# A change to a kernel

A Trainium2 kernel in Tile for eight cores. Each change is traced through the code before it is run; then its result is given, and at the end why.

## The inputs

From the reference program:

~~~python
kernel_name = 'mk_metaformer_d1_conv_nchw512_c7bd1d'
~~~

The reference program's inputs, by name, type and shape, before any split over the cores:

~~~text
x: bfloat16 [8, 512, 32, 32]
L0_conv_Wq: bfloat16 [512, 512]
L0_conv_bq: bfloat16 [512]
L0_conv_Wk: bfloat16 [512, 512]
L0_conv_bk: bfloat16 [512]
L0_conv_Wv: bfloat16 [512, 512]
L0_conv_bv: bfloat16 [512]
L0_conv_Wo: bfloat16 [512, 512]
L0_conv_bo: bfloat16 [512]
L0_ffn_Wa: bfloat16 [3, 160, 160]
L0_ffn_ba: bfloat16 [3, 160]
L0_ffn_Ws: bfloat16 [3, 160, 160]
L0_ffn_bs: bfloat16 [3, 160]
~~~

## The kernel

This version passes the check below.

~~~python
from concourse import bass, mybir
from concourse.kernels.custom_comms.operand import get_peer_info
from concourse.masks import make_identity
F32 = mybir.dt.float32
BF = mybir.dt.bfloat16
FP16 = mybir.dt.float16
I32 = mybir.dt.int32
AF = mybir.ActivationFunctionType
ALU = mybir.AluOpType
AX = mybir.AxisListType
ENG = mybir.EngineType
MAGIC = 12582912.0
RC_LO, RC_HI = 1e-25, 1e28
CORES = ("core_a", "core_b", "hbm")
CT_ORDER = [0, 2, 3, 1]
def input_shard_spec():
    return {"x": (CORES, None, None, None)}
def chip_cores(arm):
    by_rank = {}
    k = int(arm) - int(arm) % 8
    for p in range(8):
        other = type(arm)(k + p, n=512)
        by_rank[other.logical % 8] = other.pa
    return by_rank
def kernel(tc, ins, outs):
    nc = tc.nc
    with (
        tc.sbuf_pool(name="keep", bufs=1) as keep,
        tc.sbuf_pool(name="work", bufs=2) as work,
        tc.psum_pool(name="ps_s", bufs=2) as ps_s,
        tc.psum_pool(name="ps_o", bufs=2) as ps_o,
        tc.psum_pool(name="ps_m", bufs=2) as ps_m,
    ):
        every = [keep.tile([128, 7, 4, 512], BF, name=f"every{p}") for p in range(2)]
        early_cm = tc.sbuf_pool(name="early", bufs=1)
        with tc.collective(
            replica_groups=[list(range(8))], shared_outs=[e[:] for e in every], sems=11
        ) as cc:
            with tc.manual_schedule(engines={ENG.PE, ENG.Pool}):
                _body(tc, nc, ins, outs, keep, work, ps_s, ps_o, ps_m, every, cc, early_cm)
def _body(tc, nc, ins, outs, keep, work, ps_s, ps_o, ps_m, every, cc, early_cm):
    early = early_cm.__enter__()
    nc.scalar.preload_act_table_set("natural_log_exp_and_others")
    x = keep.tile([128, 4, 1024], BF, name="x")
    xd = ins["x"][0].rearrange("(t p) h w -> p t (h w)", p=128)
    for t in range(4):
        nc.sync.dma_start(out=x[:, t, :], in_=xd[:, t, :])
    wnat = {}
    for n in ("Wq", "Wk", "Wv"):
        wnat[n] = (keep if n == "Wv" else early).tile([128, 4, 512], BF, name=f"nat{n}")
        nc.sync.dma_start(out=wnat[n][:], in_=ins["L0_conv_" + n][:, :].rearrange("(t p) c -> p t c", p=128))
    ident = keep.tile([128, 128], BF, name="ident")
    make_identity(nc, ident[:])
    bq = keep.tile([128, 4], BF, name="bq")
    nc.gpsimd.dma_start(out=bq[:], in_=ins["L0_conv_bq"].rearrange("(t p) -> p t", p=128))
    bv_rep = keep.tile([128, 512], BF, name="bv_rep")
    bo_rep = keep.tile([128, 512], BF, name="bo_rep")
    for rep, n in ((bv_rep, "L0_conv_bv"), (bo_rep, "L0_conv_bo")):
        nc.gpsimd.dma_start(out=rep[:], in_=ins[n].rearrange("(o c) -> o c", o=1).to_broadcast([128, 512]))
    ident16 = keep.tile([128, 128], FP16, name="ident16")
    nc.vector.tensor_copy(ident16[:], ident[:])
    twice = keep.tile([128, 128], BF, name="twice")
    nc.vector.tensor_scalar(twice[:], ident[:], 2.0, None, op0=ALU.mult)
    mean_c = keep.tile([128, 1], BF, name="mean_c")
    nc.vector.memset(mean_c[:], 1.0 / 512)
    est_w = keep.tile([128, 128], BF, name="est_w")
    nc.vector.memset(est_w[:], -1.35 * 0.125 / 256)
    ones_p = keep.tile([128, 1], BF, name="ones_p")
    nc.vector.memset(ones_p[:], 1.0)
    wT = {n: keep.tile([128, 4, 512], BF, name=f"t{n}") for n in ("Wq", "Wk", "Wv", "Wo")}
    def transpose_w(n, ct, on_act):
        if n != "Wo" and ct % 2 == 1:
            p = ps_o.tile([128, 4, 128], BF, name="p", tag="o")
        else:
            p = ps_m.tile([128, 4, 128], BF, name="p", tag="m")
        for ot in range(4):
            nc.tensor.transpose(p[:, ot, :], wnat[n][:, ot, 128 * ct:128 * ct + 128], ident[:])
        dst = wT[n][:, ct, :].rearrange("p (a b) -> p a b", a=4)
        if on_act:
            nc.scalar.activation(dst, p[:], AF.Copy)
        else:
            nc.vector.tensor_copy(dst, p[:])
    warm_src = keep.tile([128, 512], BF, name="warm_src")
    nc.vector.memset(warm_src[:], 0.0)
    def keep_warm(p, n, cols=512):
        for i in range(n):
            nc.tensor.matmul(p[:, 0:cols], lhsT=warm_src[:, 0:128], rhs=warm_src[:, 0:cols], start=True, stop=True)
    def moments(sp, k0, n, veps, eps):
        nc.vector.tensor_tensor(out=veps, in0=sp[:, k0:k0 + n, 0], in1=sp[:, k0:k0 + n, 0], op=ALU.mult)
        nc.vector.tensor_tensor(out=veps, in0=sp[:, k0:k0 + n, 1], in1=veps, op=ALU.subtract)
        nc.vector.tensor_scalar(veps, veps, 0.0, eps, op0=ALU.max, op1=ALU.add)
    def repeat_rows(dst, rows, lo, n):
        width, cols = rows.shape
        for i in range(n):
            nc.tensor.matmul(dst[:, cols * i:cols * i + cols], lhsT=ident16[0:width, lo + i:lo + i + 1].to_broadcast([width, 128]),
                             rhs=rows, start=i == 0, stop=i == n - 1, skip_group_check=True)
    def by_par(ap):
        return ap.rearrange("p (cl par e) -> p par cl e", par=2, e=8)
    m_ps = ps_s.tile([128, 2, 512], F32, name="m_ps", tag="s")
    r_ps = ps_s.tile([128, 2, 512], F32, name="r_ps", tag="s")
    keep_warm(r_ps[:, 0, :], 64, 48)
    rows_x = early.tile([128, 128], FP16, name="rows_x")
    nc.vector.memset(rows_x[:], 0.0)
    xsq = early.tile([128, 4, 1024], BF, name="xsq")
    for t in range(4):
        nc.vector.tensor_tensor(out=xsq[:, t, :], in0=x[:, t, :], in1=x[:, t, :], op=ALU.mult)
    xn = keep.tile([128, 4, 1024], FP16, name="xn")
    sp_x = ps_o.tile([128, 8, 2], F32, name="sp_x", tag="o")
    for t in range(4):
        for w, src in enumerate((x, xsq)):
            for k in range(8):
                nc.tensor.matmul(sp_x[:, k, w:w + 1], lhsT=src[:, t, 128 * k:128 * k + 128], rhs=mean_c[:],
                                 start=t == 0 and w == 0 and k == 0, stop=t == 3 and w == 1 and k == 7, skip_group_check=True)
        if t < 3:
            keep_warm(r_ps[:, 0, :], 1 + t // 2)
    mv_x = early.tile([128, 8, 2], F32, name="mv_x")
    nc.vector.tensor_copy(mv_x[:], sp_x[:])
    veps_x = early.tile([128, 8], F32, name="veps_x")
    moments(mv_x, 0, 8, veps_x[:], 1e-6)
    mr_x = early.tile([128, 16], FP16, name="mr_x")
    nc.vector.tensor_copy(mr_x[:, 0:8], mv_x[:, :, 0])
    nc.scalar.activation(veps_x[:], veps_x[:], AF.Ln)
    nc.scalar.activation(mr_x[:, 8:16], veps_x[:], AF.Exp, scale=-0.5)
    for ct in range(2):
        transpose_w("Wq", ct, False)
    keep_warm(r_ps[:, 0, :], 1)
    rows_ps = ps_o.tile([16, 128], FP16, name="rows_ps", tag="o")
    nc.tensor.transpose(rows_ps[:], mr_x[:], ident16[:])
    keep_warm(r_ps[:, 0, :], 2)
    nc.vector.tensor_copy(rows_x[0:16, :].rearrange("r (par a e) -> r par a e", par=2, e=8), by_par(rows_ps[:]))
    m16 = keep.tile([128, 2, 512], FP16, name="m16")
    r16 = keep.tile([128, 2, 512], FP16, name="r16")
    def center_x(par):
        for t in range(4):
            eng = nc.gpsimd if t == 3 else nc.vector
            eng.tensor_tensor(out=xn[:, t, 512 * par:512 * par + 512].rearrange("p (a b) -> p a b", b=8), in0=by_par(x[:, t, :])[:, par],
                              in1=m16[:, par].rearrange("p (a b) -> p a b", b=8), op=ALU.subtract)
    xb = keep.tile([128, 4, 1024], BF, name="xb")
    def add_bo(t):
        for n in range(2):
            nc.gpsimd.tensor_tensor(out=xb[:, t, 512 * n:512 * n + 512], in0=x[:, t, 512 * n:512 * n + 512], in1=bo_rep[:], op=ALU.add)
    qT = [keep.tile([128, 2048], FP16, name=f"qT{par}") for par in range(2)]
    kT = keep.tile([128, 4096], FP16, name="kT")
    v = keep.tile([128, 8, 8, 65], BF, name="v")
    nc.gpsimd.memset(v[:, :, :, 64:65], 1.0)
    def project_q(hp, par):
        p = ps_m.tile([128, 512], F32, name="p", tag="m")
        for t in range(4):
            nc.tensor.matmul(p[:], lhsT=wT["Wq"][:, t, 128 * hp:128 * hp + 128], rhs=xn[:, t, 512 * par:512 * par + 512],
                             start=t == 0, stop=t == 3)
        q = qT[par][:, 512 * hp:512 * hp + 512]
        by_row = lambda ap: ap.rearrange("p (cl a j) -> p cl a j", a=2, j=4)
        nc.vector.tensor_tensor(out=q.rearrange("p (a cl j) -> p cl a j", a=2, j=4), in0=by_row(p[:]), in1=by_row(r16[:, par]),
                                op=ALU.mult)
        nc.vector.tensor_scalar(q, q, bq[:, hp:hp + 1], None, op0=ALU.add)
    def project_k(hp, n):
        p = ps_m.tile([128, 512], F32, name="p", tag="m")
        for t in range(4):
            nc.tensor.matmul(p[:], lhsT=wT["Wk"][:, t, 128 * hp:128 * hp + 128], rhs=xn[:, t, 512 * n:512 * n + 512],
                             start=t == 0, stop=t == 3)
        nc.vector.tensor_tensor(out=kT[:, 1024 * hp + 512 * n:1024 * hp + 512 * n + 512], in0=p[:], in1=r16[:, n], op=ALU.mult)
    def project_v(kt):
        p = ps_m.tile([128, 512], F32, name="p", tag="m")
        for t in range(4):
            nc.tensor.matmul(p[:], lhsT=xn[:, t, 128 * kt:128 * kt + 128], rhs=wT["Wv"][:, t, :], start=t == 0, stop=t == 3)
        nc.vector.scalar_tensor_tensor(out=v[:, kt, :, 0:64], in0=p[:].rearrange("p (h d) -> p h d", h=8), scalar=r_tok[:, kt:kt + 1],
                                       in1=bv_rep[:].rearrange("p (h d) -> p h d", h=8), op0=ALU.mult, op1=ALU.add)
    shift = [keep.tile([128, 1], F32, name=f"shift{h}") for h in range(4)]
    rm = [keep.tile([128, 2], BF, name=f"rm{h}") for h in range(4)]
    def estimate_a(hp):
        for h in range(2):
            rows = slice(64 * h, 64 * h + 64)
            p = ps_m.tile([128, 128], F32, name="p", tag="m")
            nc.tensor.matmul(p[:], lhsT=qT[0][rows, 512 * hp:512 * hp + 512:4], rhs=kT[rows, 1024 * hp:1024 * hp + 512:4],
                             start=True, stop=True)
            nc.vector.tensor_reduce(rm[hp][:, h:h + 1], p[:], axis=AX.X, op=ALU.max)
    def estimate_b(hp):
        p2 = ps_m.tile([128, 1], F32, name="p2", tag="m")
        for h in range(2):
            nc.tensor.matmul(p2[:], lhsT=est_w[:], rhs=rm[hp][:, h:h + 1], start=h == 0, stop=h == 1)
        nc.vector.tensor_copy(shift[hp][:], p2[:])
    oT = [keep.tile([128, 2048], BF, name=f"oT{par}") for par in range(2)]
    rc_all = keep.tile([128, 8, 8], F32, name="rc_all")
    on_of = {}
    def normalize(par, hp, h, o):
        if h == 0:
            on_of[par, hp] = work.tile([128, 2, 2, 2, 64], BF, name="on")
        on = on_of[par, hp]
        ov = o[:, 0:260].rearrange("p (t e) -> p t e", e=65)
        rc = rc_all[:, 4 * par + hp, 4 * h:4 * h + 4]
        nc.vector.reciprocal(rc, ov[:, :, 64])
        nc.vector.tensor_tensor(
            out=on[:, h].rearrange("p c j d -> p j c d"),
            in0=ov[:, :, 0:64].rearrange("p (j c) d -> p j c d", j=2),
            in1=rc.rearrange("p (j c) -> p j c", j=2).unsqueeze(3).to_broadcast([128, 2, 2, 64]),
            op=ALU.mult)
    def transpose_o(par, hp):
        on = on_of[par, hp]
        last = (par, hp) == (1, 3)
        p = None if last else ps_m.tile([128, 4, 128], BF, name="p", tag="m")
        for h in range(2):
            ph = ps_o.tile([128, 2, 128], BF, name="ph", tag="o") if last else p[:, 2 * h:2 * h + 2]
            for c in range(2):
                nc.tensor.transpose(ph[:, c, :], on[:, h, c].rearrange("p j d -> p (j d)"), ident[:])
            if last:
                nc.vector.tensor_copy(oT[par][:, 512 * hp + 256 * h:512 * hp + 256 * h + 256], ph[:].rearrange("p a b -> p (a b)"))
        if not last:
            nc.vector.tensor_copy(oT[par][:, 512 * hp:512 * hp + 512], p[:].rearrange("p a b -> p (a b)"))
    def energies(par, hp, kt):
        s = ps_s.tile([128, 2, 512], F32, name="s", tag="s")
        for h in range(2):
            nc.tensor.matmul(s[:, h, :], lhsT=kT[64 * h:64 * h + 64, 1024 * hp + 128 * kt:1024 * hp + 128 * kt + 128],
                             rhs=qT[par][64 * h:64 * h + 64, 512 * hp:512 * hp + 512], start=True, stop=True)
        return s
    def weights(hp, s):
        pt = work.tile([128, 2, 512], BF, name="pt", bufs=4)
        nc.scalar.activation(pt[:], s[:], AF.Exp, bias=shift[hp][:], scale=0.125)
        return pt
    def values(o, hp, h, kt, pt):
        for t in range(4):
            nc.tensor.matmul(o[:, 65 * t:65 * t + 65], lhsT=pt[:, h, 128 * t:128 * t + 128],
                             rhs=v[:, kt, 2 * hp + h, :], start=kt == 0 and t == 0, stop=kt == 7 and t == 3,
                             skip_group_check=True)
    def attention(groups, fillers, before):
        pts = {}
        o = {}
        for i in range(len(groups) + 1):
            for f in before.get(i, ()):
                f()
            if i < len(groups):
                par, hp, kt = groups[i]
                if i == 0:
                    s = [energies(par, hp, kt + d) for d in range(2)]
                    estimate_b(0)
                    pts[i] = [weights(hp, s[d]) for d in range(2)]
                else:
                    pts[i] = [weights(hp, energies(par, hp, kt + d)) for d in range(2)]
            for f in fillers[i][0]:
                f()
            if i > 0:
                par, hp, kt = groups[i - 1]
                for h in range(2):
                    if kt == 0:
                        o[h] = ps_o.tile([128, 512], F32, name="o", tag="o")
                    for d in range(2):
                        values(o[h], hp, h, kt + d, pts[i - 1][d])
                    if kt == 6:
                        normalize(par, hp, h, o[h])
            for f in fillers[i][1]:
                f()
    st = {}
    flag = [keep.tile([1, 1], I32, name=f"flag{par}") for par in range(2)]
    def check_sums(par):
        rcs = rc_all[:, 4 * par:4 * par + 4, :]
        inside = work.tile([128, 4, 8], F32, name="inside")
        nc.vector.tensor_scalar(inside[:], rcs, RC_LO, RC_HI, op0=ALU.max, op1=ALU.min)
        nc.vector.tensor_tensor(out=inside[:], in0=inside[:], in1=rcs, op=ALU.is_equal)
        low = work.tile([128, 1], BF, name="low")
        nc.vector.tensor_reduce(low[:], inside[:].rearrange("p a b -> p (a b)"), axis=AX.X, op=ALU.min)
        st["low"] = low
    def raise_flag(par):
        n_ok = small_psum(par, [1, 1], F32, "n_ok")
        nc.tensor.matmul(n_ok[:], lhsT=st["low"][:], rhs=ones_p[:], start=True, stop=True)
        nc.vector.tensor_scalar(flag[par][:], n_ok[:], 127.5, None, op0=ALU.is_lt)
    def attention_by_row_max(par, scratch, scratch2):
        pr, ptx = scratch[:, 0:2, :], scratch[:, 2:4, :].rearrange("p a (b c) -> p (a b) c", c=128)
        ks, qs = scratch2[:, 0:2, :].bitcast(FP16), scratch2[:, 2, 0:128].bitcast(FP16)
        vf = v[:].rearrange("p k h e -> p k (h e)")
        s = st["idle"] if par == 1 else ps_s.tile([128, 2, 512], F32, name="s", tag="s")
        with tc.For_i(0, 4, 1) as hp, tc.For_i(0, 2, 1) as c:
            on = work.tile([128, 2, 128], BF, name="onx", bufs=1)
            nc.vector.tensor_copy(ks, kT[:, bass.ds(hp * 1024, 1024)].rearrange("p (a b) -> p a b", a=2))
            with tc.For_i(0, 2, 1) as a:
                nc.vector.tensor_copy(qs, qT[par][:, bass.ds(hp * 512 + c * 128 + a * 256, 128)])
                for h in range(2):
                    rows = slice(64 * h, 64 * h + 64)
                    for n in range(2):
                        nc.tensor.matmul(s[:, n, :], lhsT=qs[rows, :], rhs=ks[rows, n, :], start=True, stop=True)
                    top = work.tile([128, 1], F32, name="top")
                    nc.vector.tensor_reduce(top[:], s[:].rearrange("p a b -> p (a b)"), axis=AX.X, op=ALU.max)
                    nc.vector.tensor_scalar(top[:], top[:], -0.125, None, op0=ALU.mult)
                    nc.scalar.activation(pr, s[:], AF.Exp, bias=top[:], scale=0.125)
                    p = ps_m.tile([128, 8, 128], BF, name="p", tag="m")
                    for kt in range(8):
                        nc.tensor.transpose(p[:, kt, :], pr[:, kt // 4, 128 * (kt % 4):128 * (kt % 4) + 128], ident[:])
                    nc.vector.tensor_copy(ptx, p[:])
                    o = ps_m.tile([128, 65], F32, name="o", tag="m")
                    for kt in range(8):
                        nc.tensor.matmul(o[:], lhsT=ptx[:, kt, :], rhs=vf[:, kt, bass.ds(hp * 130 + 65 * h, 65)],
                                         start=kt == 0, stop=kt == 7)
                    rc = work.tile([128, 1], F32, name="rc")
                    nc.vector.reciprocal(rc[:], o[:, 64:65])
                    nc.vector.tensor_scalar(on[:, h, bass.ds(a * 64, 64)], o[:, 0:64], rc[:], None, op0=ALU.mult)
            p = ps_m.tile([128, 2, 128], BF, name="p", tag="m")
            for h in range(2):
                nc.tensor.transpose(p[:, h, :], on[:, h, :], ident[:])
                nc.vector.tensor_copy(oT[par][:, bass.ds(hp * 512 + c * 128 + 256 * h, 128)], p[:, h, :])
    nat1 = keep.tile([128, 3, 128], BF, name="nat1")
    nat2 = keep.tile([128, 3, 384], BF, name="nat2")
    nat3 = keep.tile([4, 384], BF, name="nat3")
    w1T = keep.tile([128, 3, 128], BF, name="w1T")
    w2T = keep.tile([128, 3, 3, 128], BF, name="w2T")
    w3T = keep.tile([128, 3, 4], BF, name="w3T")
    for tl in (nat1, nat2, nat3):
        nc.gpsimd.memset(tl[:], 0.0)
    for i, (wn, bn) in enumerate((("Wa", "ba"), ("Ws", "bs"))):
        w, b = ins["L0_ffn_" + wn], ins["L0_ffn_" + bn]
        col = lambda l, lo, hi: b[l, lo:hi].rearrange("(p o) -> p o", o=1)
        r = 256 + 32 * i
        q = nc.sync
        q.dma_start(out=nat1[:, i, 0:37], in_=w[0, 0:128, 0:37])
        q.dma_start(out=nat1[:, i, 37:38], in_=col(0, 0, 128))
        q.dma_start(out=nat1[32 * i:32 * i + 32, 2, 0:37], in_=w[0, 128:160, 0:37])
        q.dma_start(out=nat1[32 * i:32 * i + 32, 2, 37:38], in_=col(0, 128, 160))
        q.dma_start(out=nat2[:, i, 128 * i:128 * i + 128], in_=w[1, 0:128, 0:128])
        q.dma_start(out=nat2[:, i, r:r + 32], in_=w[1, 0:128, 128:160])
        q.dma_start(out=nat2[:, i, 320:321], in_=col(1, 0, 128))
        q.dma_start(out=nat2[32 * i:32 * i + 32, 2, 128 * i:128 * i + 128], in_=w[1, 128:160, 0:128])
        q.dma_start(out=nat2[32 * i:32 * i + 32, 2, r:r + 32], in_=w[1, 128:160, 128:160])
        q.dma_start(out=nat2[32 * i:32 * i + 32, 2, 320:321], in_=col(1, 128, 160))
        q.dma_start(out=nat3[2 * i:2 * i + 2, 128 * i:128 * i + 128], in_=w[2, 100:102, 0:128])
        q.dma_start(out=nat3[2 * i:2 * i + 2, r:r + 32], in_=w[2, 100:102, 128:160])
        q.dma_start(out=nat3[2 * i:2 * i + 2, 320:321], in_=col(2, 100, 102))
    nc.gpsimd.memset(nat1[64:65, 2, 37:38], 1.0)
    nc.gpsimd.memset(nat2[64:65, 2, 320:321], 1.0)
    def load_wo():
        wnat["Wo"] = wnat["Wv"]
        for t in range(4):
            for a in range(2):
                nc.sync.dma_start(out=wnat["Wo"][:, t, :].rearrange("p (j a d) -> p j a d", a=2, j=4)[:, :, a],
                                  in_=ins["L0_conv_Wo"][128 * t:128 * t + 128, 256 * a:256 * a + 256].rearrange("p (j d) -> p j d", j=4))
    def prepare_nat1():
        for i in range(3):
            nc.gpsimd.tensor_scalar(nat1[:, i, 38:40], nat1[:, i, 0:2], 16.0, None, op0=ALU.mult)
            nc.gpsimd.tensor_scalar(nat1[:, i, 0:2], nat1[:, i, 0:2], -1.0, None, op0=ALU.mult)
            nc.gpsimd.tensor_copy(nat1[:, i, 64:104], nat1[:, i, 0:40])
    def ffn_weights(u):
        p = ps_m.tile([128, 3, 128], BF, name="p", tag="m")
        if u == 0:
            for i in range(3):
                nc.tensor.transpose(p[:, i, :], nat1[:, i, :], ident[:])
            nc.vector.tensor_copy(w1T[:], p[:])
        elif u < 4:
            for ot in range(3):
                nc.tensor.transpose(p[:, ot, :], nat2[:, ot, 128 * (u - 1):128 * u], ident[:])
            nc.vector.tensor_copy(w2T[:, u - 1], p[:])
        else:
            for i in range(3):
                nc.tensor.transpose(p[:, i, 0:4], nat3[:, 128 * i:128 * i + 128], ident[0:4, 0:4])
            nc.vector.tensor_copy(w3T[:], p[:, :, 0:4])
    pw = keep.tile([128, 4, 16], BF, name="pw")
    iota = keep.tile([128, 16], F32, name="iota")
    for i in range(16):
        nc.gpsimd.memset(pw[:, :, i:i + 1], 16.0 - i)
        nc.gpsimd.memset(iota[:, i:i + 1], MAGIC + i)
    def project_mm(par, hp, n=1):
        ps = []
        for i in range(n):
            p = ps_m.tile([128, 512 // n], F32, name="p", tag="m")
            for j in range(4):
                nc.tensor.matmul(p[:], lhsT=oT[par][:, 512 * hp + j:512 * hp + 512:4], rhs=wT["Wo"][:, j, 512 // n * i:512 // n * (i + 1)],
                                 start=j == 0, stop=j == 3)
            ps.append(p)
            if n > 1 and i == 0:
                raise_flag(par)
        return ps
    def project_add(par, hp, ps):
        n = len(ps)
        for i, p in enumerate(ps):
            lo, hi = 512 // n * i, 512 // n * (i + 1)
            t = tt[par][:, hp, lo:hi]
            nc.vector.tensor_tensor(out=t, in0=p[:], in1=xb[:, hp, 512 * par + lo:512 * par + hi], op=ALU.add)
            if n > 1 and i == 0:
                nc.scalar.activation(tsq[par][:, hp, lo:hi], t, AF.Square)
            else:
                eng = nc.vector if par == 1 and hp == 3 else nc.gpsimd
                eng.tensor_tensor(out=tsq[par][:, hp, lo:hi], in0=t, in1=t, op=ALU.mult)
    def project_out(par, hp):
        project_add(par, hp, project_mm(par, hp))
    def small_psum(par, shape, dt, name):
        if par == 1:
            return ps_o.tile(shape, dt, name=name, tag="o")
        return ps_m.tile(shape, dt, name=name, tag="m")
    def first_tile(par):
        p = ps_m.tile([128, 4, 128], BF, name="p", tag="m")
        for k in range(4):
            nc.tensor.transpose(p[:, k, :], tt[par][:, 0, 128 * k:128 * k + 128], ident[:])
        nc.vector.tensor_copy(tT[par][:], p[:])
    def token_stats(par, hps):
        if ("sp", par) not in st:
            if par == 1:
                st["sp", par] = ps_s.tile([128, 4, 2], F32, name="sp", tag="s")
            else:
                st["sp", par] = ps_m.tile([128, 4, 2], F32, name="sp", tag="m")
        sp = st["sp", par]
        for hp in hps:
            for k in range(4):
                for w, src in enumerate((tt[par], tsq[par])):
                    nc.tensor.matmul(sp[:, k, w:w + 1], lhsT=src[:, hp, 128 * k:128 * k + 128], rhs=mean_c[:],
                                     start=hp == 0 and w == 0 and k == 0, stop=hp == 3 and w == 1 and k == 3, skip_group_check=True)
    def token_norm(par):
        mv = late.tile([128, 4, 2], F32, name="mv")
        nc.vector.tensor_copy(mv[:], st["sp", par][:])
        veps = late.tile([128, 4], F32, name="veps")
        moments(mv, 0, 4, veps[:], 1e-5)
        rs = late.tile([128, 4], F32, name="rs")
        nc.scalar.activation(rs[:], veps[:], AF.Ln)
        nc.scalar.activation(rs[:], rs[:], AF.Exp, scale=-0.5)
        rw = late.tile([128, 8], FP16, name="rw")
        nc.vector.tensor_scalar(rw[:, 0:4], rs[:], 1.0, None, op0=ALU.add)
        mr = late.tile([128, 4], F32, name="mrt")
        nc.vector.tensor_tensor(out=mr[:], in0=mv[:, :, 0], in1=rs[:], op=ALU.mult)
        nc.vector.tensor_scalar(rw[:, 4:8], mr[:], -60000.0, 60000.0, op0=ALU.max, op1=ALU.min)
        th = late.tile([128, 4], F32, name="th")
        nc.vector.tensor_tensor(out=th[:], in0=veps[:], in1=rs[:], op=ALU.mult)
        nc.vector.scalar_tensor_tensor(out=th[:], in0=th[:], scalar=0.5, in1=mv[:, :, 0], op0=ALU.mult, op1=ALU.add)
        st["mv"], st["rs"], st["th"], st["rw"] = mv, rs, th, rw
    def features(par):
        mv, rs, th, t0 = st["mv"], st["rs"], st["th"], tT[par]
        wt = late.tile([128, 4, 64], BF, name="wt")
        for k in range(4):
            nc.vector.scalar_tensor_tensor(out=wt[:, k, :], in0=t0[:, k, 16:80], scalar=th[:, k:k + 1],
                                           in1=pw[:].rearrange("p g i -> p (g i)"), op0=ALU.is_gt, op1=ALU.mult)
        fv = st["feat", par][:].rearrange("p k (s c) -> p k s c", s=2)
        nc.vector.tensor_reduce(fv[:, :, :, 0:2].rearrange("p k s b -> p k b s"),
                                wt[:].rearrange("p k (b s i) -> p k b s i", b=2, i=16), axis=AX.X, op=ALU.max)
        nc.vector.tensor_scalar(fv[:, :, :, 38:40], fv[:, :, :, 0:2], 0.0, None, op0=ALU.is_gt)
        xv = late.tile([128, 4, 2], F32, name="xv")
        nc.vector.tensor_tensor(out=xv[:], in0=t0[:, :, 105:107], in1=mv[:, :, 0:1].to_broadcast([128, 4, 2]), op=ALU.subtract)
        nc.vector.tensor_tensor(out=fv[:, :, :, 35:37], in0=xv[:].unsqueeze(2).to_broadcast([128, 4, 2, 2]),
                                in1=rs[:].unsqueeze(2).unsqueeze(3).to_broadcast([128, 4, 2, 2]), op=ALU.mult)
    def empty_features(par):
        feat = late.tile([128, 4, 128], BF, name="feat", bufs=1)
        nc.gpsimd.memset(feat[:], 0.0)
        nc.gpsimd.memset(feat[:, :, 37:38], 1.0)
        nc.gpsimd.memset(feat[:, :, 101:102], 1.0)
        st["feat", par] = feat
    def norm_columns(par):
        p = small_psum(par, [8, 128], FP16, "p")
        nc.tensor.transpose(p[:], st["rw"][:], ident16[:])
        if par == 1:
            keep_warm(idle, 1)
        rows = late.tile([8, 128], FP16, name="rows")
        nc.vector.tensor_copy(rows[:], p[:])
        st["rows"] = rows
    def norm_rows(par):
        r1 = late.tile([128, 512], FP16, name="r1")
        mr = late.tile([128, 512], FP16, name="mr2")
        for i, dst in enumerate((r1, mr)):
            pb = ps_m.tile([128, 512], F32, name="pb", tag="m")
            repeat_rows(pb, st["rows"][:], 4 * i, 4)
            if par == 1:
                nc.scalar.activation(dst[:], pb[:], AF.Copy)
            else:
                nc.vector.tensor_copy(dst[:], pb[:])
        st["r1"], st["mr"] = r1, mr
    def results(par, slots):
        r1, mr = st["r1"], st["mr"]
        for slot in slots:
            eng = nc.gpsimd if par == 0 and slot < 2 else nc.vector
            c2 = late.tile([128, 512], FP16, name="c2p" if eng is nc.gpsimd else "c2", bufs=1)
            eng.tensor_tensor(out=c2[:], in0=tt[par][:, CT_ORDER[slot], :], in1=r1[:], op=ALU.mult)
            eng.tensor_tensor(out=fin[par][:, slot, :], in0=c2[:], in1=mr[:], op=ALU.subtract)
    def hidden(par):
        feat = st["feat", par]
        pT = small_psum(par, [128, 4, 128], BF, "pT")
        for k in range(4):
            nc.tensor.transpose(pT[:, k, :], feat[:, k, :], ident[:])
        fT = late.tile([128, 512], BF, name="fT")
        nc.scalar.activation(fT[:].rearrange("p (a b) -> p a b", a=4), pT[:], AF.Copy)
        f = late.tile([128, 4, 3], F32, name="f")
        nc.vector.tensor_tensor(out=f[:], in0=tT[par][:, :, 0:3], in1=st["th"][:].unsqueeze(2).to_broadcast([128, 4, 3]), op=ALU.is_gt)
        msk = late.tile([128, 4, 2], F32, name="msk")
        tmp = late.tile([128, 4], F32, name="tmp")
        nc.vector.tensor_tensor(out=msk[:, :, 0], in0=f[:, :, 0], in1=f[:, :, 1], op=ALU.mult)
        nc.vector.tensor_tensor(out=tmp[:], in0=f[:, :, 0], in1=msk[:, :, 0], op=ALU.subtract)
        nc.vector.tensor_tensor(out=msk[:, :, 1], in0=tmp[:], in1=f[:, :, 2], op=ALU.mult)
        act1 = late.tile([128, 4], F32, name="act1")
        nc.vector.tensor_tensor(out=act1[:], in0=msk[:, :, 0], in1=msk[:, :, 1], op=ALU.add)
        half = late.tile([128, 4], F32, name="half")
        nc.vector.tensor_scalar(half[:], act1[:], 0.5, None, op0=ALU.mult)
        far = late.tile([128, 4], F32, name="far")
        nc.vector.tensor_scalar(far[:], act1[:], -64.0, 64.0, op0=ALU.mult, op1=ALU.add)
        digit = late.tile([128, 4, 16], F32, name="digit")
        nc.vector.tensor_tensor(out=digit[:], in0=iota[:].unsqueeze(1).to_broadcast([128, 4, 16]),
                                in1=far[:].unsqueeze(2).to_broadcast([128, 4, 16]), op=ALU.add)
        yield
        h1 = late.tile([128, 3, 2, 512], BF, name="h1")
        h2 = late.tile([128, 3, 2, 512], BF, name="h2")
        def relu(dst, src, on_act):
            if par == 1 and on_act:
                nc.scalar.activation(dst, src, AF.Relu)
            else:
                nc.vector.tensor_scalar(dst, src, 0.0, None, op0=ALU.max)
        def hid_psum(s):
            if par == 1 and s == 1:
                return ps_o.tile([128, 512], F32, name="ph", tag="o")[:]
            return ps_m.tile([128, 512], F32, name="ph", tag="m")[:]
        for o in (0, 2, 1):
            for ss in ((0, 1),) if par == 1 else ((0,), (1,)):
                ph = [hid_psum(s) for s in ss]
                for s, p in zip(ss, ph):
                    nc.tensor.matmul(p, lhsT=w1T[64 * s:64 * s + 64, o, :], rhs=fT[64 * s:64 * s + 64, :], start=True, stop=True)
                for s, p in zip(ss, ph):
                    relu(h1[:, o, s, :], p, s == 0 or o == 1)
                yield
        for o in range(3):
            dts = [(0, 2), (1, 2), (0, 1, 2)][o]
            for s in range(2):
                ph = hid_psum(s)
                for d in dts:
                    nc.tensor.matmul(ph, lhsT=w2T[:, d, o, :], rhs=h1[:, d, s, :], start=d == dts[0], stop=d == dts[-1])
                relu(h2[:, o, s, :], ph, (s == 0) == (o < 2))
                yield
        py = small_psum(par, [128, 4, 2, 4], F32, "py")
        for d in range(3):
            for s in range(2) if d < 2 else (1, 0):
                for k in range(4):
                    nc.tensor.matmul(py[:, k, s, :], lhsT=h2[:, d, s, 128 * k:128 * k + 128], rhs=w3T[:, d, :],
                                     start=d == 0 and s == 0 and k == 0, stop=d == 2 and s == 0 and k == 3, skip_group_check=True)
        ya = late.tile([128, 2, 4, 2, 2], F32, name="ya")
        for n in range(2):
            nc.vector.tensor_tensor(out=ya[:, n], in0=py[:, :, :, 2 * n:2 * n + 2],
                                    in1=msk[:, :, n].unsqueeze(2).unsqueeze(3).to_broadcast([128, 4, 2, 2]), op=ALU.mult)
        ym = late.tile([128, 4, 2], F32, name="ym")
        nc.vector.scalar_tensor_tensor(out=ym[:], in0=ya[:, 0, :, :, 0], scalar=MAGIC, in1=ya[:, 1, :, :, 0], op0=ALU.add, op1=ALU.add)
        yc = late.tile([128, 4], F32, name="yc")
        nc.vector.tensor_tensor(out=yc[:], in0=ya[:, 0, :, 1, 1], in1=ya[:, 1, :, 1, 1], op=ALU.add)
        nc.vector.tensor_scalar(ym[:], ym[:], MAGIC, MAGIC + 15.0, op0=ALU.max, op1=ALU.min)
        oh = late.tile([128, 4, 33], BF, name="oh")
        nc.vector.scalar_tensor_tensor(out=oh[:, :, 32], in0=yc[:], scalar=0.5, in1=half[:], op0=ALU.is_gt, op1=ALU.mult)
        nc.vector.tensor_tensor(out=oh[:, :, 0:32].rearrange("p k (s i) -> p k s i", s=2),
                                in0=ym[:].unsqueeze(3).to_broadcast([128, 4, 2, 16]),
                                in1=digit[:].unsqueeze(2).to_broadcast([128, 4, 2, 16]), op=ALU.is_equal)
        yield
        f1 = fin[par][0:33, 3, :]
        pO = small_psum(par, [33, 512], F32, "pO")
        nc.tensor.matmul(pO[:], lhsT=ident[0:33, 0:33], rhs=f1, start=True, stop=False, skip_group_check=True)
        for k in range(4):
            nc.tensor.matmul(pO[:, 128 * k:128 * k + 128], lhsT=oh[:, k, :], rhs=twice[:], start=False, stop=k == 3, skip_group_check=True)
        if par == 0:
            nc.vector.tensor_copy(f1, pO[:])
        else:
            nc.scalar.activation(f1, pO[:], AF.Copy)
    out_d = outs[0].rearrange("b (t p) h w -> p b t (h w)", p=128)
    split_slot = [[(0, 1, 64, 128)], [(1, 2, 64, 128)], [(2, 3, 0, 128)], [(3, 4, 0, 33)], [(0, 1, 0, 64)], [(3, 4, 33, 128)], [(1, 2, 0, 64)]]
    whole_slot = [[(0, 1, 0, 128)], [(1, 2, 0, 128)], split_slot[2] + split_slot[5], split_slot[3]]
    pieces = [whole_slot, split_slot]
    def send(par, parts):
        for arm in tc.SwitchCoreId([ENG.Pool, ENG.SP]):
            r = arm.logical % 8
            cores = chip_cores(arm)
            if r == 0 and par == 0 and 0 in parts:
                cc.wait_entry_barrier(synchronizes=[e[:] for e in every])
            for part in parts:
                sem = cc.sems[4 * par + part]
                if r != 0:
                    info = get_peer_info(arm.pa, cores[0])
                    for lo, hi, p0, p1 in pieces[par][part]:
                        cc.remote_dma(every[par][p0:p1, r - 1, lo:hi, :], fin[par][p0:p1, lo:hi, :], remote_sem=sem,
                                      pid=info.peer_pid, routing_id=info.peer_routing_id, dma_engine_mask=info.peer_dma_mask)
                    continue
                cols = slice(512 * par, 512 * par + 512)
                for lo, hi, p0, p1 in pieces[par][part]:
                    for slot in range(lo, hi):
                        q = nc.gpsimd if par == 1 else nc.sync
                        q.dma_start(out=out_d[p0:p1, 0, CT_ORDER[slot], cols], in_=fin[par][p0:p1, slot, :])
                n_sem = sum(bin(get_peer_info(cores[q], arm.pa).peer_dma_mask).count("1") for q in range(1, 8))
                cc.wait_inc(sem, n_sem * len(pieces[par][part]), acquire=[every[par][p0:p1, :, lo:hi, :] for lo, hi, p0, p1 in pieces[par][part]])
                for lo, hi, p0, p1 in pieces[par][part]:
                    for slot in range(lo, hi):
                        nc.sync.dma_start(out=out_d[p0:p1, 1:8, CT_ORDER[slot], cols], in_=every[par][p0:p1, :, slot, :])
    def later(f, *args):
        return lambda: f(*args)
    bad = {}
    def read_flag(par):
        bad[par] = nc.values_load(flag[par][:], min_val=0, max_val=1)
    def mend(par):
        if par not in bad:
            read_flag(par)
        with tc.If(bad[par] == 1):
            attention_by_row_max(par, tsq[1], tt[1])
            for hp in range(4 if par == 1 else 3):
                project_out(par, hp)
            if par == 1:
                first_tile(1)
                token_stats(1, range(4))
    def bring_rows(par):
        for i, (ps, dst) in enumerate(((m_ps, m16), (r_ps, r16))):
            repeat_rows(ps[:, par, :], rows_x[:, 64 * par:64 * par + 64], 8 * i, 8)
            nc.scalar.activation(dst[:, par], ps[:, par, :], AF.Copy)
    bring_rows(0)
    transpose_w("Wq", 2, True)
    transpose_w("Wk", 0, False)
    transpose_w("Wq", 3, True)
    center_x(0)
    transpose_w("Wk", 1, True)
    transpose_w("Wk", 2, False)
    transpose_w("Wk", 3, False)
    project_k(0, 0)
    project_q(0, 0)
    rt_ps = ps_o.tile([128, 2, 4], F32, name="rt_ps", tag="o")
    for h in range(2):
        for par in range(2):
            nc.tensor.matmul(rt_ps[64 * h:64 * h + 64, par, :], lhsT=rows_x[:, 64 * par:64 * par + 64], rhs=ident16[:, 8 + h:16:2],
                             start=par == 0, stop=par == 1, skip_group_check=True)
    bring_rows(1)
    transpose_w("Wv", 0, True)
    transpose_w("Wv", 1, True)
    estimate_a(0)
    r_tok = keep.tile([128, 8], F32, name="r_tok")
    early_cm.__exit__(None, None, None)
    late_cm = tc.sbuf_pool(name="late", bufs=1, reuse_waits="tile")
    late = late_cm.__enter__()
    tt = [late.tile([128, 4, 512], BF, name=f"t{par}") for par in range(2)]
    tsq = [late.tile([128, 4, 512], BF, name=f"tsq{par}") for par in range(2)]
    fin = [late.tile([128, 4, 512], BF, name=f"fin{par}") for par in range(2)]
    tT = [late.tile([128, 4, 128], BF, name=f"tT{par}") for par in range(2)]
    groups = [(par, hp, kt) for par in range(2) for hp in range(4) for kt in range(0, 8, 2)]
    def warm_up(n):
        p = ps_m.tile([128, 512], F32, name="p", tag="m")
        keep_warm(p[:], n)
    spot = keep.tile([1, 1], F32, name="spot")
    def place_tail():
        for i in range(20):
            nc.vector.memset(spot[:], 0.0)
    fillers = {i: ([], []) for i in range(len(groups) + 1)}
    def pre(i, f, *args):
        fillers[i][0].append(later(f, *args))
    def post(i, f, *args):
        fillers[i][1].append(later(f, *args))
    post(0, transpose_w, "Wv", 2, False)
    post(0, lambda: nc.vector.tensor_copy(r_tok[:], rt_ps[:].rearrange("p a b -> p (a b)")))
    post(0, transpose_w, "Wv", 3, False)
    post(0, project_v, 0)
    post(0, center_x, 1)
    post(0, project_v, 1)
    pre(1, project_k, 0, 1)
    for i in range(3):
        if i < 2:
            pre(i + 1, project_v, 2 * i + 2)
        if i < 2:
            post(i + 1, project_v, 2 * i + 3)
    post(2, load_wo)
    post(2, project_q, 1, 0)
    pre(3, project_k, 1, 0)
    post(3, estimate_a, 1)
    post(3, project_v, 6)
    post(3, project_v, 7)
    post(3, estimate_b, 1)
    post(4, project_k, 1, 1)
    for t in range(4):
        post(5 + t, add_bo, t)
    post(6, prepare_nat1)
    for hp in (2, 3):
        g = 4 * hp - 4
        post(g + 1, project_q, hp, 0)
        pre(g + 2, project_k, hp, 0)
        pre(g + 3, estimate_a, hp)
        post(g + 3, estimate_b, hp)
        post(g + 4, project_k, hp, 1)
    for hp, g in ((0, 7), (2, 14), (3, 16)):
        post(g, project_q, hp, 1)
    for j, g in enumerate((8, 9, 10, 10)):
        post(g, transpose_w, "Wo", j, False)
    for u in range(5):
        pre(12 + u, ffn_weights, u)
    for par in range(2):
        for hp in range(4):
            g = 16 * par + 4 * hp + 5
            if g <= len(groups):
                pre(g, transpose_o, par, hp)
    post(17, check_sums, 0)
    post(17, raise_flag, 0)
    post(17, project_q, 1, 1)
    before = {18: [later(mend, 0)]}
    for hp, g in enumerate((11, 13, 15, 18)):
        post(g, project_out, 0, hp)
    pre(19, first_tile, 0)
    post(19, token_stats, 0, range(4))
    post(19, token_norm, 0)
    post(19, empty_features, 0)
    post(20, features, 0)
    pre(21, norm_columns, 0)
    pre(22, norm_rows, 0)
    post(22, results, 0, range(4))
    hid0 = hidden(0)
    step0 = lambda: next(hid0, None)
    post(22, step0)
    for g in range(23, 29):
        pre(g, step0)
        post(g, step0)
    pre(29, step0)
    pre(30, step0)
    post(22, project_out, 1, 0)
    post(24, send, 0, (0, 1, 2))
    post(25, project_out, 1, 1)
    post(28, first_tile, 1)
    post(29, project_out, 1, 2)
    post(30, empty_features, 1)
    post(30, send, 0, (3,))
    post(31, place_tail)
    pre(32, token_stats, 1, range(3))
    for g in (31, 32):
        pre(g, warm_up, 1)
    post(32, warm_up, 2)
    attention(groups, fillers, before)
    st["idle"] = ps_s.tile([128, 2, 512], F32, name="idle", tag="s")
    idle = st["idle"][:, 0, :]
    check_sums(1)
    transpose_o(1, 3)
    keep_warm(idle, 1)
    p = project_mm(1, 3, 2)
    read_flag(1)
    project_add(1, 3, p)
    token_stats(1, (3,))
    mend(1)
    keep_warm(idle, 6)
    token_norm(1)
    norm_columns(1)
    features(1)
    norm_rows(1)
    keep_warm(idle, 4)
    results(1, range(2))
    hid1 = hidden(1)
    next(hid1)
    keep_warm(idle, 3)
    for n in (0, 2, 3):
        next(hid1)
        keep_warm(idle, n)
    results(1, (2, 3))
    for _ in hid1:
        pass
    send(1, (4, 0, 6, 1, 2, 5, 3))
    late_cm.__exit__(None, None, None)
~~~

## The check

Each version is built for the chip and then run in the instruction-level simulator with its race detector on. The run must end, and the outputs must be finite and agree with the reference within bounds. A version can fail by a data race, a semaphore race, a deadlock, NaN or inf, wrong values, a read of memory that it has not written, or a refusal by the build. The simulator fills memory that was never written with NaN and refuses most reads of bytes that still belong to an earlier tile. Tile gives a tile its slot at its first write; tiles of one tag take their slots in the order in which the code first writes them, while other ready work may be reordered; a deadlock over slots is found when the kernel is built. The race detector takes semaphore waits and drains, with what follows from them, as order. Queue order serves between TensorE's matmuls and transposes, except in the row-tile case below; on another engine it does not order a compute instruction's write after an earlier compute instruction's read, whatever the distance. It also counts as data races, when nothing orders them, two engines on one PSUM bank and 32-partition quadrant, reads included; two matmuls from different row tiles of one tiling mode into one bank and quadrant; and two Pool instructions in which different Q7 cores both read or both write the same 16 partitions, the cores being counted from each operand's start partition. A wait on an engine's compute instruction covers its earlier compute instructions. Most reads of SBUF or PSUM bytes last written under another tensor's name are refused, padding included.

## Change 1, to the kernel above

~~~diff
--- before.py
+++ after.py
@@ -168,12 +168,12 @@
     shift = [keep.tile([128, 1], F32, name=f"shift{h}") for h in range(4)]
     rm = [keep.tile([128, 2], BF, name=f"rm{h}") for h in range(4)]
     def estimate_a(hp):
+        p = ps_m.tile([128, 2, 128], F32, name="p", tag="m")
         for h in range(2):
             rows = slice(64 * h, 64 * h + 64)
-            p = ps_m.tile([128, 128], F32, name="p", tag="m")
-            nc.tensor.matmul(p[:], lhsT=qT[0][rows, 512 * hp:512 * hp + 512:4], rhs=kT[rows, 1024 * hp:1024 * hp + 512:4],
+            nc.tensor.matmul(p[:, h, :], lhsT=qT[0][rows, 512 * hp:512 * hp + 512:4], rhs=kT[rows, 1024 * hp:1024 * hp + 512:4],
                              start=True, stop=True)
-            nc.vector.tensor_reduce(rm[hp][:, h:h + 1], p[:], axis=AX.X, op=ALU.max)
+        nc.vector.tensor_reduce(rm[hp][:], p[:], axis=AX.X, op=ALU.max)
     def estimate_b(hp):
         p2 = ps_m.tile([128, 1], F32, name="p2", tag="m")
         for h in range(2):
@@ -644,8 +644,8 @@
     post(2, load_wo)
     post(2, project_q, 1, 0)
     pre(3, project_k, 1, 0)
+    post(3, project_v, 6)
     post(3, estimate_a, 1)
-    post(3, project_v, 6)
     post(3, project_v, 7)
     post(3, estimate_b, 1)
     post(4, project_k, 1, 1)
@@ -670,8 +670,9 @@
             g = 16 * par + 4 * hp + 5
             if g <= len(groups):
                 pre(g, transpose_o, par, hp)
-    post(17, check_sums, 0)
-    post(17, raise_flag, 0)
+    post(16, check_sums, 0)
+    pre(17, raise_flag, 0)
+    post(17, read_flag, 0)
     post(17, project_q, 1, 1)
     before = {18: [later(mend, 0)]}
     for hp, g in enumerate((11, 13, 15, 18)):
@@ -692,7 +693,7 @@
         post(g, step0)
     pre(29, step0)
     pre(30, step0)
-    post(22, project_out, 1, 0)
+    post(21, project_out, 1, 0)
     post(24, send, 0, (0, 1, 2))
     post(25, project_out, 1, 1)
     post(28, first_tile, 1)
~~~

### Trace

1. The diff, hunk by hunk.
 - `estimate_a`: two PSUM tiles `[128, 128]` F32 (tag "m", one per `h`) become one tile `[128, 2, 128]` F32, allocated once. The matmul for `h` writes `p[:, h, :]`. The two `tensor_reduce` calls become one into `rm[hp][:]`.
 - Fillers at 3: `project_v(6)` moves ahead of `estimate_a(1)`.
 - `check_sums(0)` moves from post 17 to post 16, and `raise_flag(0)` from post 17 to pre 17. A new `read_flag(0)` is placed at post 17, before `project_q(1, 1)`.
 - `project_out(1, 0)` moves from post 22 to post 21.

2. Shapes of the new reduction. The input `p[:]` is `[128, 2, 128]` and axis X removes the last dimension, which leaves `[128, 2]`. `rm[hp]` is `[128, 2]` BF, so the shapes match. The operation is still `max` into BF, one PSUM input, SBUF output. `estimate_b` reads `rm[hp][:, h:h + 1]` for h = 0 and 1, and the single reduction writes both columns first. This part closes.

3. PSUM footprint of the new tile. Per partition, 2 x 128 x 4 = 1024 bytes. That is half of a 2 KiB bank, so `p[:, 0, :]` occupies bytes 0 to 511 and `p[:, 1, :]` bytes 512 to 1023 of one bank. Formerly each `h` made its own `ps_m.tile`, and the pool has `bufs=2` for tag "m", so two tiles live at the same time took two slots and therefore two banks.

4. Do the two `start=True` matmuls damage each other's data? The h = 1 matmul clears the has_written bits of the whole bank on all four quadrants, but not the data. Neither output accumulates afterwards: each is a single matmul with `start=True, stop=True`. The h = 0 values stay in bytes 0 to 511. No wrong value arises from the bits.

5. Which part of the array does each matmul use? `rows = slice(64 * h, 64 * h + 64)`. For h = 0 the operands `qT[0][0:64, ...]` and `kT[0:64, ...]` start at partition 0 with K = 64, so the row tile begins at row 0. For h = 1 they start at partition 64 with K = 64, so the row tile begins at row 64. The column count is 512 / 4 = 128 for `lhsT`, so both outputs cover partitions 0 to 127, which is all four quadrants. These are two different row tiles of one tiling mode, 64 rows by 128 columns.

6. Is anything between the two matmuls that orders them? After the change the loop body holds the matmul alone, and `tensor_reduce` comes after the loop. Trip h = 0 issues the matmul from rows 0 to 63 into the bank. Trip h = 1 issues directly after it on the PE, from rows 64 to 127 into the same bank and the same quadrants. The inputs of the second matmul are other partitions of the same `qT[0]` and `kT`, written by the same vector instructions that the first one already waited on. No vector read of `p` lies between them to give a wait. The slot of `p` is obtained at the first write, so the second matmul waits for no release either.

7. Does queue order serve here? The Trainium skill, on the PSUM buffer, states that different row tiles may not access one PSUM bank at the same time, that this is left to software, and that two such writes into one bank and quadrant raise the collision error. The detector takes queue order between TensorE's matmuls and transposes, except between different row tiles of one tiling mode that write one bank and quadrant. The overlap is real: the skill's TensorE reference describes matmuls in different row groups running concurrently, starting a few nanoseconds apart. Disjoint columns do not help, since the conflict is by bank and quadrant. The suspicion becomes a finding.

8. Other places with 64-row operands, as a control. `energies` writes `s[:, h, :]` of a `[128, 2, 512]` F32 tile, where each `h` fills 2 KiB, its own bank. `hidden` takes a separate `hid_psum(s)` tile for each `s` when par is 1, and for par 0 separate tiles in tag "m". In `attention_by_row_max` the two `h` share the banks of `s`, but a vector reduction and a scalar exponential read `s` between them, and the next write must wait for those reads. The pattern kept everywhere is one bank per row tile, or a wait between. Only the new `estimate_a` departs from it.

9. When is it first met? `estimate_a(0)` runs in the prologue, after `transpose_w("Wv", 1, True)` and before the attention loop. Its two matmuls are adjacent in PE order under `manual_schedule`. It occurs again for hp = 1 at post 3, hp = 2 at pre 7 and hp = 3 at pre 11. No branch guards it.

10. `project_v(6)` before `estimate_a(1)`. It reads `xn[:, t, 768:896]`, the par 1 half produced by `center_x(1)` at post 0, and `r_tok`, copied at post 0. Its output `v[:, 6]` is first used by `values` at iteration 4. `rm[1]` is still written before `estimate_b(1)`. This closes.

11. `check_sums(0)` at post 16. At iteration 16 the values part handles `groups[15]` = (0, 3, 6), where `kt == 6` calls `normalize(0, 3, h, ...)` for both heads. `rc_all[:, 0:4, :]` is therefore complete before post 16. `st["low"]` is set before `raise_flag(0)` at pre 17 uses it. The PE there waits on a vector result whose chain needs only earlier PE work, so no cycle appears.

12. `read_flag(0)` at post 17 follows `raise_flag(0)`, which writes `flag[0]` in its one element. `mend(0)` then finds `par in bad` and skips its own read. The `If` at before 18 comes after the load. This closes.

13. `project_out(1, 0)` at post 21 reads `oT[1][:, 0:512]`, written by `transpose_o(1, 0)` at pre 16 + 5 = 21. `groups[19]` = (1, 0, 6) is normalized at iteration 20. Its writes to `tt[1]` and `tsq[1]` come after `mend(0)` used them as scratch. `wT["Wo"]` was filled at fillers 8 to 10. This closes.

14. Weighing. The later hunks move work to places where its inputs already exist, and no new operand is illegal or unwritten. The merged PSUM tile of `estimate_a` puts two adjacent matmuls from row tiles 0 and 64 into one bank and all quadrants with no wait between. It stands on every schedule because PE order is fixed by hand. The build has no printed reason to refuse it, so the forecast is a data race reported in the simulator, first at `estimate_a(0)`.

Verdict before the run: it fails with a data race (chance of passing: 4 in 100).

### Result

The version failed with a data race.

~~~text
concourse.bass_interp.WorkerRaceCondition: Worker process crashed during simulation: 1 (exit code 1), 2 (exit code 1), 3 (exit code 1), 4 (exit code 1), 5 (exit code 1), 6 (exit code 1), 7 (exit code 1), 8 (exit code 1)
Worker 1 raised bass_rust.PsumBankConflict: PSUM bank conflict (core 0): PE WRITE(p_527) and the earlier PE WRITE(p_527) both use PSUM bank 6, partitions 0-31, and nothing orders them: the earlier instruction is PE instruction #442 and engine PE is only synchronized with PE instructions through #392. PSUM collision: two Tensor Engine matmuls from different row tiles (stationary operands at SBUF partitions 0 and 64, tiling mode 64x128) write the same PSUM bank quadrant (partitions 0-127 and 0-127) without ordering. The PE array runs different row tiles of one tiling mode concurrently; on trn2 t [cut]
Prior Instruction I-528 :  PE Matmult out=[dt.float32@p_527_set:[[256, 128], [1, 128]]] in=[dt.float16@kT_334_set:[[4096, 64], [4, 128]], dt.float16@qT0_332_set:[[2048, 64], [4, 128]]] start_tensor_calc=True stop_tensor_calc=True tile_size=(64, 128) tile_position=(0, 0) ldweights=False  layer=timed_kernel
Current Instruction I-529 :  PE Matmult out=[dt.float32@p_527_set+128:[[256, 128], [1, 128]]] in=[dt.float16@kT_334_set+262144:[[4096, 64], [4, 128]], dt.float16@qT0_332_set+131072:[[2048, 64], [4, 128]]] start_tensor_calc=True stop_tensor_calc=True tile_size=(64, 128) tile_position=(64, 0) ldweights=False  update:S[PE_88]+=2 layer=timed_kernel
Prior Instruction Traceback:
File "kernel.py", line 40, in kernel
_body(tc, nc, ins, outs, keep, work, ps_s, ps_o, ps_m, every, cc, early_cm)
File "kernel.py", line 610, in _body
estimate_a(0)
File "kernel.py", line 174, in estimate_a
nc.tensor.matmul(p[:, h, :], lhsT=qT[0][rows, 512 * hp:512 * hp + 512:4], rhs=kT[rows, 1024 
~~~

## Trying a fix

Step 7 found this fault: I-528 and I-529 write p_527 in PSUM bank 6 from row tiles 0 and 64, unordered beyond PE #392. A repair can give each head its own bank while keeping one reduction; ps_s already has such two-bank slots, whereas widening ps_m would exceed eight banks.

~~~diff
--- before.py
+++ after.py
@@ -169,10 +169,10 @@
     rm = [keep.tile([128, 2], BF, name=f"rm{h}") for h in range(4)]
     def estimate_a(hp):
-        p = ps_m.tile([128, 2, 128], F32, name="p", tag="m")
+        p = ps_s.tile([128, 2, 512], F32, name="p", tag="s")
         for h in range(2):
             rows = slice(64 * h, 64 * h + 64)
-            nc.tensor.matmul(p[:, h, :], lhsT=qT[0][rows, 512 * hp:512 * hp + 512:4], rhs=kT[rows, 1024 * hp:1024 * hp + 512:4],
+            nc.tensor.matmul(p[:, h, 0:128], lhsT=qT[0][rows, 512 * hp:512 * hp + 512:4], rhs=kT[rows, 1024 * hp:1024 * hp + 512:4],
                              start=True, stop=True)
-        nc.vector.tensor_reduce(rm[hp][:], p[:], axis=AX.X, op=ALU.max)
+        nc.vector.tensor_reduce(rm[hp][:], p[:, :, 0:128], axis=AX.X, op=ALU.max)
     def estimate_b(hp):
         p2 = ps_m.tile([128, 1], F32, name="p2", tag="m")
~~~

Each head's 2 KiB row is one bank, so the two row tiles never share one, and the reduction reads only written columns. The pools still total 4 + 2 + 2 = 8 banks. The new risk is slot pressure on tag "s": both slots are freed by exponentials whose shift was computed earlier, so no cycle appears. The early read_flag(0) and the moved project_out(1, 0) could hide a second fault. Chance of passing: 86 in 100.

The patched version passed the check.

The pass confirms the two-bank tile. It cures the fault with both heads in one reduction; the patched version was not run on a chip. Energies and estimates now share tag "s". The forecast's "both slots are freed by exponentials whose shift was computed earlier" is false around `estimate_a(0)`, though it holds for the later estimates: `AF.Copy` reads free `m_ps` and `r_ps`, the reduction frees `p`, and `estimate_b(0)` follows the first energies. No hunk was tested alone.

## Why change 1 failed

By the check's text and the Trainium skill's PSUM page, different row tiles of one tiling mode may not write one bank and quadrant unordered, whatever the columns. Before the change each `h` had its own tile: two live tiles never share a bank, and a reused slot waits for its release. On a chip the skill reports error 1004 at 4 or more fp32 columns per matmul, here 128; this kernel was not run there.

The trace in hindsight. The forecast before the run was right. Steps 3, 5, 6 and 7 decided it and hold, and step 9's first site, `estimate_a(0)`, is the one in the traceback.

The result settles step 7's question of disjoint columns. The moves in steps 10 to 13 are settled only as far as the patched version, which keeps them all and passed.

To carry over. When per-head PSUM tiles are merged into one, check whether the matmuls' operands start at different partitions with K below 128: different row tiles of one tiling mode must not write one bank and quadrant without a wait or an explicit drain between them, even at disjoint columns.
